# A change to a kernel

A Trainium2 kernel in raw Bass for eight cores. Each change is traced through the code before it is run; then its result is given, and at the end why.

## The inputs

The reference program's inputs, by name, type and shape, before any split over the cores:

~~~text
L0_attn_hidden_states: float32 [8, 2048, 1024]
L0_attn_Wq: float32 [256, 1024]
L0_attn_Wk: float32 [256, 1024]
L0_attn_Wv: float32 [1024, 1024]
L0_attn_Wo: float32 [1024, 1024]
L0_attn_g_weight: float32 [64]
L0_ffn_W1: float32 [4096, 1024]
L0_ffn_b1: float32 [4096]
L0_ffn_W2: float32 [1024, 4096]
L0_ffn_b2: float32 [1024]
~~~

## The kernel

This version passes the check below. Parts that the changes do not touch are left out, as marked.

~~~python
import contextlib
import math
import numpy as np
import concourse.bass as bass
import concourse.mybir as mybir
from concourse.bass_utils import run_bass_kernel_spmd
F32 = mybir.dt.float32
BF16 = mybir.dt.bfloat16
AF = mybir.ActivationFunctionType
ALU = mybir.AluOpType
AX = mybir.AxisListType.X
T = 2048
D = 1024
E = 64
FF = 4096
NT = 16
KD = 8
NI = 32
NJ = 32
SC = 1.0 / math.sqrt(32.0)
BI = 4.0 / math.sqrt(32.0)
KB = 1024
SBUF_BASE = 16512
EMPTIED_BY = {"q": "D", "k": "D", "qk": "D", "qg": "A", "qv": "AD", "s": "A",
              "vk": "AD", "v": "A", "kx": "A", "q2": "A", "vv": "A", "v1": "A", "t": "A",
              "wo": "D", "th": "D"}
TH_SLOT = 26
def ln_tile(i):
    return {0: 5, 1: 6, 2: 8, 3: 9}.get(i, i + 7 if i <= 8 else None)
LN_LATE = {0: 4, 2: 7, 4: 10}
def turned_first(i):
    t = ln_tile(i - 1) if i else None
    return () if t is None else (t,)
def turned_late(i):
    return (LN_LATE[i],) if i in LN_LATE else ()
def own_unit(n):
    if 16 <= n < 28:
        return ("kx", n)
    return ("v", n) if n % 16 == 15 else ("vk", n)
def side_unit(i):
    B, ph = i // 4, i % 4
    if i < 16:
        base = 16 + 4 * (B - 1)
        if B == 0:
            return (None, None, ("qk", 1), ("qg", 1))[ph]
        return (("vv", base), ("qk", B + 1), ("qv", B + 1), ("v1", base + 3))[ph]
    elif B < 7 and ph in (1, 2):
        return (("qk", "qg")[ph - 1], B + 1)
    return None
def side_value(B):
    return 16 + 4 * (B - 2) + 2
def value_unit(n):
    if not 16 <= n < 28:
        return own_unit(n)
    m, r = divmod(n - 16, 4)
    return (("vv", n), ("vv", n - 1), ("qv", m + 2), ("v1", n))[r]
def square_unit(B):
    return ("qv" if 2 <= B <= 4 else "qg", B)
N_FIRST = 17
N_SETUP = 26
# ... lines 61 to 79 left out
UNITS = unit_table()
UID = {u: n for n, u in enumerate(UNITS)}
A_DONE = []
D_DONE = []
# ... lines 84 to 86 left out
PAIR_NO = [(n - UID[("s", 31)]) % 2 for n in range(len(UNITS))]
# ... lines 88 to 91 left out
LAST_ON_PAIR = [max([m for m in range(n) if PAIR_NO[m] == PAIR_NO[n]], default=None)
                for n in range(len(UNITS))]
LOADS = [("a1", n) for n in range(16)] + [("t1", n) for n in range(12)]
# ... lines 95 to 97 left out
LID = {x: n for n, x in enumerate(LOADS)}
STG = [n % 2 for n in range(28)] + [None] * (len(LOADS) - 28)
# ... lines 100 to 103 left out
ORD = [STG[:n + 1].count(STG[n]) for n in range(len(LOADS))]
GP_Q = {3: 1, 6: 2, 10: 3, 14: 4, 18: 5, 22: 6, 26: 7}
GP_LOADS = {8: [0, 1], 25: [16], 26: [17], 30: [18]}
# ... lines 107 to 110 left out
T_PE = 4
# ... lines 112 to 114 left out
def updates(i):
    return i + 1 if i < 15 else i
NU = 16
NG = 2 * NU
PRODUCTS = ("P1", "P7", "P5", "P6", "P2", "P4", "P3")
def up_order():
    order = []
    for g in range(NG):
        for name in PRODUCTS:
            if name not in ("P7", "P4"):
                order.append((g, name))
            elif g >= 2:
                order.append((g - 1, name))
        if g == 0:
            order += [(0, "P7"), (0, "P4")]
    return order + [(NG - 1, "P7"), (NG - 1, "P4")]
UP_NO = {x: n + 1 for n, x in enumerate(up_order())}
DOWN_NO = {}
for _q in (0, 1):
    for _b in ("C11", "C12", "C21", "C22"):
        DOWN_NO[(_q, _b)] = len(DOWN_NO) + 1
for _q in range(2, 8):
    for _b in ("P1", "P5", "P6", "P2", "P7", "P3", "P4"):
        DOWN_NO[(_q, _b)] = len(DOWN_NO) + 1
OUT = []
for _q in range(8):
    _a, _b = 8 * (_q // 4) + _q % 4, 8 * (_q // 4) + 4 + _q % 4
    if _q < 2:
        OUT += [("C11", _a, 0), ("C12", _a, 1), ("C21", _b, 0), ("C22", _b, 1)]
    else:
        OUT += [("C11", _a, 0), ("C22", _b, 1), ("C12", _a, 1), ("C21", _b, 0)]
def out_no(q, name):
    return 4 * q + [x[0] for x in OUT[4 * q:4 * q + 4]].index(name)
LAST_OF = {"C11": "P2", "C22": "P7", "C12": "P3", "C21": "P4"}
ROW_SUM_AT = {21: "T1", 23: "T2", 25: "T4", 27: "T3"}
SIGN_AT = {20: 0, 22: 1, 24: 2, 26: 3, 28: 4, 29: 5, 30: 6, 31: 7}
def build_program():
    nc = bass.Bass("TRN2", target_bir_lowering=False)
    x_d = nc.dram_tensor("x", [T, D], F32, kind="ExternalInput").ap()
    wqk_d = nc.dram_tensor("wqk", [2, 128, KD, 256], F32, kind="ExternalInput").ap()
    wv_d = nc.dram_tensor("wv", [2, KD, 128, 512], F32, kind="ExternalInput").ap()
    wo_d = nc.dram_tensor("wo", [KD, 2, 128, 512], F32, kind="ExternalInput").ap()
    g_d = nc.dram_tensor("g128", [128, 1], F32, kind="ExternalInput").ap()
    w1_d = nc.dram_tensor("w1r", [16, 4, 128, 512], F32, kind="ExternalInput").ap()
    b1_d = nc.dram_tensor("b1r", [128, 32], F32, kind="ExternalInput").ap()
    w2_d = nc.dram_tensor("w2r", [16, 4, 128, 512], F32, kind="ExternalInput").ap()
    b2_d = nc.dram_tensor("b2r", [1, D], F32, kind="ExternalInput").ap()
    out_d = nc.dram_tensor("out", [T, D], F32, kind="ExternalOutput").ap()
    res_scr = nc.dram_tensor("res_scr", [T, D], F32, kind="Internal").ap()
    h_scr = nc.dram_tensor("h_scr", [NJ, 128, 4, 256], BF16, kind="Internal").ap()
    def at(name, shape, dt, off_kb):
        return nc.alloc_sbuf_tensor_at(name, shape, dt,
                                       offset=SBUF_BASE + int(off_kb * KB))
# ... lines 168 to 183 left out
    u2 = at("u2", [128, 2, 512], F32, 184)
    stg2 = [at(f"sta{n}", [128, 2048], F32, kb) for n, kb in enumerate((100, 108, 188))]
    w2r_at = (188, 192, 196, 72, 100, 104, 108, 112, 76, 84, 88, 92, 96, 64, 68, 80)
    wr = [at(f"wr{u}", [128, 4, 512], BF16, kb) for u, kb in enumerate(w2r_at)]
    tw = {"T1": at("tw1", [128, 16, 512], BF16, 0),
          "T2": at("tw2", [128, 16, 512], BF16, 16),
          "T4": at("tw4", [128, 16, 512], BF16, 48)}
    hS = {"S1": at("hS1", [128, 16, 128], BF16, 200),
          "S2": at("hS2", [128, 16, 128], BF16, 184),
          "S4": at("hS4", [128, 16, 128], BF16, 32)}
    ds5 = at("ds5", [128, 512], F32, 180)
    du2 = at("du2", [128, 512], F32, 182)
    res = at("res", [128, 4, 512], F32, 36)
    xs = at("xs", [128, 2, 512], F32, 44)
    rst = at("rst", [128, 3, D], F32, 64)
    wqk = at("wqk_sb", [128, 2, KD, 256], BF16, 76)
    wv = at("wv_sb", [128, 2, KD, 512], BF16, 84)
    xr = at("xr", [128, 4, D], F32, 60)
    xn_tm = at("xn_tm", [128, 2, D], BF16, 200)
    ident = at("ident", [128, 128], BF16, 196.25)
    hio = at("hio", [128, 8], F32, 48.25)
    htmp = at("htmp", [128, 8], F32, 48.5)
    hmask = at("hmask", [128, 8], F32, 48.75)
    wo = at("wo_sb", [128, KD, D], BF16, 100)
    yT = at("yT", [128, NT, KD, 128], BF16, 116)
    qblk = at("qblk", [128, 2, 8, 512], BF16, 148)
# ... lines 210 to 223 left out
    KX = at("KX", [128, 8, 64], BF16, 196.5)
# ... lines 225 to 231 left out
    C_G, C_EPS, C_BI, C_Z, C_O, C_J = 0, 1, 2, 3, 4, 12
# ... lines 233 to 235 left out
    C_ST = 80
    C_MV = 104
    C_SD = 108
    C_RC = 110
    C_SS = 112
    C_SR = 128
    C_RI = 144
    C_ONES = 256
    def cc(col, n=1):
        return consts[:, col:col + n]
    nc.const_aps.register(F32, 0.0, cc(C_Z))
    nc.const_aps.register(F32, 1.0, cc(C_O))
    pSS = nc.alloc_psum_tensor("pSS", [128, 1024], F32)
    pST = nc.alloc_psum_tensor("pST", [128, 1024], F32)
    pY = nc.alloc_psum_tensor("pY", [128, 1024], F32)
    pW = nc.alloc_psum_tensor("pW", [128, 1024], F32)
    def set_of(g):
        return (pSS, pST) if g == 0 or g % 2 else (pW, pY)
    def set_before(g):
        return {0: None, 1: 0, 2: None}.get(g, g - 2)
    def up_bank(g, name):
        v, w = set_of(g)
        return {"C11": v[:, 0:512], "C12": v[:, 512:1024],
                "C21": w[:, 0:512], "C22": w[:, 512:1024]}[name]
    def down_bank(q, name):
        v, w = (pSS, pST) if q % 2 else (pW, pY)
        return {"C11": v[:, 0:512], "C12": v[:, 512:1024],
                "C21": w[:, 0:512], "C22": w[:, 512:1024]}[name]
    def h_part(q, u, par, half):
        return hP[u // 8][:, q % 4, 2 * (u % 8) + par, half, :]
    def h_parts(q, jh, par, half):
        return hP[jh][:, q % 4, par:16:2, half, :]
    def bank(key, half=0):
        t = (pSS, pW, pY)[PAIR_NO[UID[key]]]
        return t[:, 512 * half:512 * half + 512]
    def banks(key):
        return (pSS, pW, pY)[PAIR_NO[UID[key]]][:]
    ctx = contextlib.ExitStack()
    def S(name):
        return ctx.enter_context(nc.semaphore(name))
    class Ring:
        def __init__(self, name, k):
            self.s = [S(f"{name}{n}") for n in range(k)]
        def inc(self, dma, i):
            dma.then_inc(self.s[i % len(self.s)], 16)
        def wait_done(self, e, i):
            e.wait_ge(self.s[i % len(self.s)], 16 * (i // len(self.s) + 1))
    dC = S("dC"); dB2 = S("dB2"); dX = Ring("dX", 4); dA2 = Ring("dA2", 3)
    dQK = [S("dQK0"), S("dQK1")]; dV0 = [S("dV0a"), S("dV0b")]; dV1 = [S("dV1a"), S("dV1b")]; dWO = S("dWO")
    dQS = S("dQS"); dQP = S("dQP"); dQR = S("dQR"); dYT = Ring("dYT", 2); dXS = Ring("dXS", 2)
    dRS = Ring("dRS", 3); dRL = Ring("dRL", 4); dO = Ring("dO", 4)
    dL = [S(f"dL{n}") for n in range(6)]
    sIO = S("sIO"); gMK = S("gMK"); sMS = S("sMS"); sSU = S("sSU")
    sLB = S("sLB"); sLA = S("sLA"); sLS = S("sLS"); sLR = S("sLR"); sXN = S("sXN")
    pWU = S("pWU"); pYD = S("pYD"); pU = S("pU")
    pTH = S("pTH"); pT = S("pT"); pP = S("pP"); pD = S("pD"); pDU = S("pDU")
    aT = S("aT"); aW = S("aW"); aYS = S("aYS"); aRS = S("aRS"); aS0 = S("aS0")
    sA1 = S("sA1"); sA1D = S("sA1D"); sA2 = [S("sA2a"), S("sA2d")]; sSG = S("sSG"); sRW = S("sRW"); aG = S("aG")
    aSD = S("aSD"); aS5 = S("aS5"); aU2 = S("aU2")
    aDS = S("aDS"); aD5 = S("aD5"); aDU = S("aDU")
    dQM = S("dQM"); dW = S("dW"); dKF = S("dKF"); dRD = S("dRD"); dRC = S("dRC")
    dNM = S("dNM"); dS1 = S("dS1"); sTR = S("sTR"); sTH = S("sTH"); sTC = S("sTC")
    sWOG = S("sWOG"); sT1 = S("sT1"); sT2 = S("sT2"); sTA = S("sTA")
    dRB = S("dRB"); dRX = S("dRX"); dOE = S("dOE"); dRU = S("dRU")
    dC12 = S("dC12"); dC22 = S("dC22"); sTS = S("sTS")
    sWA = S("sWA"); sWS = S("sWS"); sTW = S("sTW"); sTWA = S("sTWA"); sHA = S("sHA")
    sH = {"S1": S("sH1"), "S2": S("sH2"), "S3": S("sH3"), "S4": S("sH4")}
    dHS = [S("dHS0"), S("dHS1")]; dHL = Ring("dHL", 8)
    def load_done(e, key):
        n = LID[key]
        e.wait_ge(dL[STG[n]], 16 * ORD[n])
    def unit_filled(e, key):
        e.wait_ge(pWU, UID[key] + 1)
    def unit_emptied(e, key):
        if "A" in EMPTIED_BY[key[0]]:
            e.wait_ge(aW, A_DONE[UID[key]])
        if "D" in EMPTIED_BY[key[0]]:
            e.wait_ge(dW, D_DONE[UID[key]])
    def bank_free(e, key):
        m = LAST_ON_PAIR[UID[key]]
        if m is not None:
            unit_emptied(e, UNITS[m])
    def q_ready(e, B):
        unit_emptied(e, ("qk" if B else "q", B))
    def k_ready(e, B):
        unit_emptied(e, ("qk" if B else "k", B))
    TURN = (pW, pSS, pST, pY)
    def product(e, g, name):
        e.wait_ge(pP, UP_NO[(g, name)])
    def down_product(e, q, name):
        e.wait_ge(pD, DOWN_NO[(q, name)])
    def evicted(e, q, name):
        e.wait_ge(dOE, out_no(q, name) + 1)
    def turned(e, t):
        if t < T_PE:
            e.wait_ge(aT, t + 1)
        else:
            unit_emptied(e, ("t", t))
    Q_SHARE = 4
    def values(n):
        return v2[:, n - 16, :] if 16 <= n < 28 else vk[:, n % 2, 0:512]
    def q_block(e, B, heads, done):
        q_ready(e, B)
        for h in heads:
            e.dma_start(out=qblk[16 * h:16 * h + 16, B % 2, h, :],
                        in_=qkT[16 * h:16 * h + 16, B % 2, 0, :]).then_inc(done, 16)
    def sync_stream(e):
        def x_in(t):
            dX.inc(e.dma_start(out=xr[:, t % 4, :],
                               in_=x_d[t * 128:(t + 1) * 128, :]), t)
        def x_next(t):
            e.wait_ge(sXN, t + 1)
            if t == 0:
                e.wait_ge(dQK[0], 16)
            elif t <= 2:
                e.wait_ge(dV0[t - 1], 16)
            if t + 4 < NT:
                x_in(t + 4)
# ... lines 354 to 357 left out
        def q_raw(B):
            q_ready(e, B)
            for g in range(2):
                e.dma_start(out=qf1[64:128, B % 2, g, :],
                            in_=qkT[64 * g:64 * g + 64, B % 2, 0, :]).then_inc(dQR, 16)
        def y_out(i):
            e.wait_ge(dNM, i + 1)
            if i >= 2:
                dYT.wait_done(e, i - 2)
            dYT.inc(e.dma_start(
                out=yT[:, i % 16, 4 * (i // 16):4 * (i // 16) + 4, :],
                in_=ytm[:, i % 2, :].rearrange("p (b i) -> p b i", b=4, i=128),
                transpose=True), i)
        def res_out(c):
            unit_emptied(e, ("wo", 16 + c))
            dRS.inc(e.dma_start(out=res_scr[c * 128:(c + 1) * 128, :],
                                in_=rst[:, c % 3, :]), c)
# ... lines 375 to 395 left out
        def a2_in(n):
            if n >= 3:
                e.wait_ge(sA2[(n - 3) % 2], (n - 3) // 2 + 1)
            else:
                unit_filled(e, ("wo", 31))
            dA2.inc(e.dma_start(
                out=stg2[n % 3][:].rearrange("p (m f) -> p m f", m=4, f=512),
                in_=w2_d[n].rearrange("m p f -> p m f")), n)
        for n in range(16):
            a2_in(n)
        def res_in(n):
            name, t, dh = OUT[n]
            if n >= 4:
                dO.wait_done(e, n - 4)
            dRL.inc(e.dma_start(out=res[:, n % 4, :],
                                in_=res_scr[t * 128:(t + 1) * 128,
                                            dh * 512:(dh + 1) * 512]), n)
            if n >= 2:
                e.wait_ge(dRX, n - 1)
            dXS.inc(e.dma_start(out=xs[:, n % 2, :],
                                in_=x_d[t * 128:(t + 1) * 128,
                                        dh * 512:(dh + 1) * 512]), n)
        e.wait_ge(sT2, 16)
        for c in range(13, 16):
            dRS.wait_done(e, c)
        for n in range(32):
            res_in(n)
        for n in range(28, 32):
            dO.wait_done(e, n)
    def gp_stream(e):
        e.iota(tio[:].rearrange("p a b -> p (a b)"), [[1, 128]], base=0,
               channel_multiplier=-1,
               allow_small_or_imprecise_dtypes=True).then_inc(sIO, 1)
        e.iota(hio[:], [[-16, 8]], base=0, channel_multiplier=1,
               allow_small_or_imprecise_dtypes=True).then_inc(sIO, 1)
# ... lines 431 to 448 left out
        def wo_in(n):
            e.dma_start(
                out=wo[:, 2 * n:2 * n + 2, :].rearrange("p k (h f) -> p (k h) f",
                                                        h=2, f=512),
                in_=wo_d[2 * n:2 * n + 2].rearrange("k h p f -> p (k h) f")
            ).then_inc(dWO, 16)
        def load(n):
            kind, u = LOADS[n]
            before = [m for m in range(n) if STG[m] == STG[n]]
            if before:
                was, wu = LOADS[before[-1]]
                if was == "a1" and wu in A1_DVE:
                    e.wait_ge(sA1D, A1_DVE.index(wu) + 1)
                elif was == "a1":
                    e.wait_ge(sA1, A1_ACT.index(wu) + 1)
                else:
                    e.wait_ge({"t1": sT1, "t2": sT2}[was], wu + 1)
            if kind == "t2" and u < 2:
                e.wait_ge(sA2[1], 7 + u)
            if kind == "t2" and u in (8, 9):
                product(e, NG - 1, "P4")
            src = w1_d[u] if kind in ("a1", "t1") else w2_d[u]
            e.dma_start(out=stg[STG[n]][:].rearrange("p (m f) -> p m f", m=4, f=512),
                        in_=src.rearrange("m p f -> p m f")).then_inc(dL[STG[n]], 16)
        for i in range(NI):
            am = Am[:, i % 2, :, :]
# ... lines 475 to 481 left out
            if i in GP_Q:
                q_block(e, GP_Q[i], range(8 - Q_SHARE, 8), dQP)
            if i in (4, 5, 6, 10):
                wo_in({4: 0, 5: 1, 6: 2, 10: 3}[i])
# ... lines 486 to 489 left out
            for n in GP_LOADS.get(i, []):
                load(n)
        for n in range(19, len(LOADS)):
            load(n)
        for par in range(2):
            e.wait_ge(dHS[par], 16 * NU)
        for q in range(4):
            down_product(e, q, "C22" if q < 2 else "P4")
            for jh in range(2):
                dHL.inc(e.dma_start(
                    out=hP[jh][:, q, :, :, :].rearrange("p j h t -> p j (h t)"),
                    in_=h_scr[16 * jh:16 * jh + 16, :, q, :].rearrange(
                        "j p x -> p j x")), 2 * q + jh)
    def vec_stream(e):
        su = [0]
        def pub(ins):
            su[0] += 1
            ins.then_inc(sSU, 1)
        def fence():
            e.wait_ge(sSU, su[0])
        def ln_a(t):
            dX.wait_done(e, t)
            s6 = C_ST + 12 * (t % 2)
            e.bn_stats(cc(s6, 6), xr[:, t % 4, 0:512]).then_inc(sLB, 1)
            e.bn_stats(cc(s6 + 6, 6), xr[:, t % 4, 512:1024]).then_inc(sLB, 1)
            e.wait_ge(sLB, 2 * t + 2)
            e.bn_aggr(cc(C_MV + 2 * (t % 2), 2), cc(s6, 12)).then_inc(sLA, 1)
        def ln_b(t):
            e.wait_ge(sLS, t + 1)
            e.reciprocal(cc(C_RC + t % 2), cc(C_SD + t % 2)).then_inc(sLR, 1)
            if t >= T_PE + 2:
                unit_filled(e, ("t", t - 2))
            elif t >= 2:
                e.wait_ge(pT, t - 1)
            e.wait_ge(sLR, t + 1)
            e.tensor_scalar(xn_tm[:, t % 2, :], xr[:, t % 4, :],
                            cc(C_MV + 2 * (t % 2)), cc(C_RC + t % 2),
                            ALU.subtract, ALU.mult).then_inc(sXN, 1)
# ... lines 528 to 587 left out
        def empty_first(kind, half):
            unit_filled(e, (kind, 0))
            e.tensor_copy(qkT[:, 0, half, :], bank((kind, 0))).then_inc(dW, 1)
        def empty_qk(B):
            unit_filled(e, ("qk", B))
            e.tensor_copy(qkT[:, B % 2, :, :].rearrange("p a t -> p (a t)"),
                          banks(("qk", B))).then_inc(dW, 1)
        def empty_kx(n):
            key = own_unit(n)
            if key[0] == "vk":
                unit_filled(e, key)
                e.tensor_copy(vk[:, n % 2, 512:1024], bank(key, 1)).then_inc(dW, 1)
        def empty_v(B):
            unit_filled(e, ("qv", B))
            e.tensor_copy(values(side_value(B)), bank(("qv", B), 1)).then_inc(dW, 1)
# ... lines 603 to 634 left out
        def rms_and_scale(i):
            b = i % 2
            e.wait_ge(aRS, i + 1)
            ri = cc(C_RI + 8 * b, 8)
            e.reciprocal(ri, cc(C_SR + 8 * b, 8)).then_inc(dRC, 1)
            if i >= 2:
                dYT.wait_done(e, i - 2)
            e.wait_ge(dRC, i + 1)
            e.tensor_tensor(
                ytm[:, b, :].rearrange("p (h f) -> p h f", h=8, f=E),
                pY[:, 512 * b:512 * b + 512].rearrange("p (h f) -> p h f", h=8, f=E),
                ri.unsqueeze(2).broadcast_to([128, 8, E]), ALU.mult).then_inc(dNM, 1)
        def square_sums(i):
            b = i % 2
            e.wait_ge(aYS, i + 1)
            e.tensor_reduce(cc(C_SS + 8 * b, 8),
                            ysq[:].rearrange("p (h f) -> p h f", h=8, f=E),
                            AX, ALU.add).then_inc(dRD, 1)
        def empty_wo(i):
            c = i - 16
            unit_filled(e, ("wo", i))
            if c >= 3:
                dRS.wait_done(e, c - 3)
            if c == 0:
                e.wait_ge(dB2, 16)
            e.tensor_tensor(rst[:, c % 3, :], banks(("wo", i)), b2bc[:],
                            ALU.add).then_inc(dW, 1)
        def abs_sum(key, col):
            load_done(e, key)
            e.tensor_reduce(cc(col), stg[STG[LID[key]]][:], AX, ALU.add,
                            apply_absolute_value=True).then_inc(sA1D, 1)
        def sum_part(i):
            if i in A1_SLOT and A1_SLOT.index(i) in A1_DVE:
                n = A1_SLOT.index(i)
                abs_sum(("a1", n), C_A1 + n)
        def abs_sum2(n):
            dA2.wait_done(e, n)
            e.tensor_reduce(cc(C_A2 + n), stg2[n % 3][:], AX, ALU.add,
                            apply_absolute_value=True).then_inc(sA2[1], 1)
        def threshold(src, n, col):
            e.tensor_scalar(cc(C_TH), src, 1.0 / (FF * D), 1e-8, ALU.mult,
                            ALU.max).then_inc(sTH, 1)
            e.wait_ge(sTH, n + 1)
            e.tensor_scalar(cc(col), cc(C_TH), 0.5, None, ALU.mult).then_inc(sTC, 1)
            e.tensor_scalar(cc(col + 1), cc(C_TH), -0.5, None,
                            ALU.mult).then_inc(sTC, 1)
            e.wait_ge(sTC, 2 * n + 2)
        tern = [0]
        def ternary(dst, key, col, done, part=slice(0, 2048)):
            load_done(e, key)
            src = stg[STG[LID[key]]][:, part]
            dst = dst[:, part]
            e.tensor_single_scalar(dst, src, cc(col + 1), ALU.is_lt).then_inc(sTA, 1)
            tern[0] += 1
            e.wait_ge(sTA, tern[0])
            last = e.scalar_tensor_tensor(dst, src, cc(col), dst, ALU.is_gt,
                                          ALU.subtract)
            if part.stop == 2048:
                last.then_inc(done, 1)
        def ternary1(u, part=slice(0, 2048)):
            if u == 1:
                unit_filled(e, own_unit(31))
            if u == 2:
                for c in (13, 14, 15):
                    dRS.wait_done(e, c)
            if u >= 3:
                product(e, 2 * (u - 3) + 1, "P4")
            ternary(w1c[u % 3][:, 0:4, :].rearrange("p m f -> p (m f)"),
                    ("t1", u), C_T1, sT1, part)
        def sums1(u):
            w = w1c[u % 3]
            e.wait_ge(sT1, u + 1)
            e.tensor_tensor(w[:, 4, :], w[:, 2, :], w[:, 3, :], ALU.add).then_inc(sWA, 1)
            e.wait_ge(sWA, 2 * u + 1)
            e.tensor_tensor(w[:, 5, :], w[:, 4, :], w[:, 0, :],
                            ALU.subtract).then_inc(sWA, 1)
            e.tensor_tensor(w[:, 2, :], w[:, 0, :], w[:, 2, :], ALU.subtract)
            e.wait_ge(sWA, 2 * u + 2)
            e.tensor_tensor(w[:, 6, :], w[:, 1, :], w[:, 5, :],
                            ALU.subtract).then_inc(sWS, 1)
        def ternary2(u):
            load_done(e, ("t2", u))
            e.wait_ge(sSG, u + 1)
            dst = wr[u][:].rearrange("p j f -> p (j f)")
            e.scalar_tensor_tensor(dst, stg[STG[LID[("t2", u)]]][:], cc(C_T2), dst,
                                   ALU.is_gt, ALU.min).then_inc(sT2, 1)
        def row_sum(name, p):
            a, b = slice(8 * p, 8 * p + 4), slice(8 * p + 4, 8 * p + 8)
# ... lines 723 to 739 left out
        def add12(g):
            product(e, g, "P3")
            e.wait_ge(aU2, g + 1)
            b = up_bank(g, "C12")
            e.tensor_tensor(b, b, u2[:, g % 2, :], ALU.add).then_inc(dC12, 1)
        def add22(g):
            product(e, g, "P7")
            e.wait_ge(aS5, g + 1)
            m = set_before(g)
            if m is not None:
                e.wait_ge(aG, 2 * m + 2)
            e.tensor_tensor(up_bank(g, "C22"), up_bank(g, "C21"), s5[:, g % 2, :],
                            ALU.add).then_inc(dC22, 1)
        empty_first("q", 0)
        q_ready(e, 0)
# ... lines 755 to 760 left out
        for i in range(NI):
            B = i // 4
# ... lines 763 to 809 left out
            if i == TH_SLOT - 1:
                e.wait_ge(sA1, len(A1_ACT))
                e.wait_ge(sA1D, len(A1_DVE))
                e.tensor_reduce(cc(C_S1), cc(C_A1, 16), AX, ALU.add).then_inc(sTR, 1)
            if i == TH_SLOT:
                unit_filled(e, ("th", 0))
# ... lines 816 to 832 left out
        for g in range(2, NG):
# ... lines 834 to 845 left out
            if g == 18:
                e.wait_ge(sA2[0], 8)
                e.wait_ge(sA2[1], 8)
                e.tensor_reduce(cc(C_S2), cc(C_A2, 16), AX, ALU.add).then_inc(sTR, 1)
            if g == 19:
                e.wait_ge(pTH, 1)
# ... lines 852 to 855 left out
        add12(NG - 1)
        def sums2(u, name):
            t1, t2, t4 = (tw[k][:, u, :] for k in ("T1", "T2", "T4"))
            w = wr[u]
            if name == "T1":
                e.wait_ge(sT2, u + 1)
                e.tensor_tensor(t1, w[:, 1, :], w[:, 0, :], ALU.subtract).then_inc(sTWA, 1)
            elif name == "T2":
                e.wait_ge(sTWA, u + 1)
                e.tensor_tensor(t2, w[:, 3, :], t1, ALU.subtract).then_inc(sTW, 1)
            elif name == "T3":
                if u == NU - 1:
                    down_product(e, 1, "C22")
                else:
                    e.wait_ge(pDU, u + 1)
                e.tensor_tensor(w[:, 1, :], w[:, 3, :], w[:, 1, :],
                                ALU.subtract).then_inc(sTW, 1)
            else:
                e.tensor_tensor(t4, w[:, 2, :], t2, ALU.subtract).then_inc(sTW, 1)
        hs = [0]
        def own_sum(ins):
            hs[0] += 1
            ins.then_inc(sHA, 1)
# ... lines 879 to 902 left out
        for u in range(len(SIGN_AT), NU):
            ternary2(u)
            while done < 2 * (u - 7):
                sums2(done, "T1")
                sums2(done, "T2")
                done += 1
        for name in ("S1", "S2", "S3", "S4"):
            sums_h(2, name)
        for u in range(NU):
            sums2(u, "T4")
        def out_part(n):
            q = n // 4
            name, t, dh = OUT[n]
            r = res[:, n % 4, :]
            dRL.wait_done(e, n)
            dXS.wait_done(e, n)
            e.tensor_tensor(r, r, xs[:, n % 2, :], ALU.add).then_inc(dRX, 1)
            e.wait_ge(dRX, n + 1)
            if q >= 2 and name == "C22":
                e.wait_ge(aD5, q - 1)
                e.tensor_tensor(r, r, ds5[:], ALU.add).then_inc(dRU, 1)
                e.wait_ge(dRU, 2 * (q - 2) + 1)
            if q >= 2 and name == "C12":
                e.wait_ge(aDU, q - 1)
                e.tensor_tensor(r, r, du2[:], ALU.add).then_inc(dRU, 1)
                e.wait_ge(dRU, 2 * (q - 2) + 2)
            down_product(e, q, name if q < 2 else LAST_OF[name])
            src = "C21" if q >= 2 and name == "C22" else name
            e.tensor_tensor(r, down_bank(q, src), r, ALU.add).then_inc(dOE, 1)
        for n in range(4):
            out_part(n)
        for u in range(NU):
            sums2(u, "T3")
        for n in range(4, 8):
            out_part(n)
        for q in range(2, 8):
            more = q + 1 < 8
            if more:
                sums_h(q + 1, "S1")
# ... lines 942 to 949 left out
    def sca_stream(e):
        e.wait_ge(sSU, 4)
        e.activation(cc(C_J), cc(C_Z), AF.Sqrt)
        def ln_sqrt(t):
            e.wait_ge(sLA, t + 1)
            e.activation(cc(C_SD + t % 2), cc(C_MV + 2 * (t % 2) + 1), AF.Sqrt,
                         bias=cc(C_EPS)).then_inc(sLS, 1)
        def empty_own(n):
            key = own_unit(n)
            unit_filled(e, key)
            if key[0] in ("vk", "v"):
                ins = e.copy(vk[:, n % 2, 0:512], bank(key))
            else:
                ins = e.copy(vk[:, n % 2, 512:1024], bank(key))
            ins.then_inc(aW, 1)
        def empty_turned(t):
            unit_filled(e, ("t", t))
            e.copy(xnT[:, t, :, :].rearrange("p k f -> p (k f)"),
                   banks(("t", t))).then_inc(aW, 1)
        def features_q(n):
            unit_filled(e, ("q2", n))
            e.activation(qf0[:, n % 2, :, :].rearrange("p h f -> p (h f)"),
                         banks(("q2", n)), AF.Square).then_inc(aW, 1)
# ... lines 973 to 985 left out
        def rms_sqrt(i):
            e.wait_ge(dRD, i + 1)
            e.activation(cc(C_SR + 8 * (i % 2), 8), cc(C_SS + 8 * (i % 2), 8), AF.Sqrt,
                         scale=1.0 / E, bias=cc(C_EPS)).then_inc(aRS, 1)
        def abs_sum(key, col, done):
            load_done(e, key)
            buf = stg[STG[LID[key]]][:]
            e.activation(buf, buf, AF.Abs, accum_out=cc(col)).then_inc(done, 1)
        def sum_part(i):
            if i in A1_SLOT and A1_SLOT.index(i) in A1_ACT:
                n = A1_SLOT.index(i)
                abs_sum(("a1", n), C_A1 + n, sA1)
        def turn_out(t):
            e.wait_ge(pT, t + 1)
            e.copy(xnT[:, t, :, :].rearrange("p k f -> p (k f)"),
                   TURN[t][:]).then_inc(aT, 1)
# ... lines 1002 to 1044 left out
        def seed(g):
            product(e, g, "P1")
            if g == 2:
                unit_emptied(e, ("wo", 30))
            elif g:
                e.wait_ge(aG, 2 * set_before(g) + 2)
            e.copy(up_bank(g, "C21"), up_bank(g, "C11")).then_inc(aSD, 1)
        def keep5(g):
            product(e, g, "P5")
            if g >= 2:
                e.wait_ge(dC22, g - 1)
            e.copy(s5[:, g % 2, :], up_bank(g, "C12")).then_inc(aS5, 1)
        def keep_u2(g):
            product(e, g, "P6")
            if g >= 2:
                e.wait_ge(dC12, g - 1)
            e.copy(u2[:, g % 2, :], up_bank(g, "C21")).then_inc(aU2, 1)
        def gelu(g, par):
            u, p = g // 2, g % 2
# ... lines 1064 to 1078 left out
        def abs_sum2(n):
            dA2.wait_done(e, n)
            buf = stg2[n % 3][:]
            e.activation(buf, buf, AF.Abs, accum_out=cc(C_A2 + n)).then_inc(sA2[0], 1)
        def sign2(u):
            load_done(e, ("t2", u))
            if u == 0:
                e.wait_ge(sTC, 4)
                e.wait_ge(sA2[0], 8)
                e.wait_ge(sA2[1], 8)
            if u == 3:
                for c in (13, 14, 15):
                    dRS.wait_done(e, c)
            if u in (4, 5):
                e.wait_ge(sT2, 4)
            elif u in (6, 7):
                e.wait_ge(sT2, 3)
            elif u >= 8:
                product(e, NG - 1, "P4")
            if u == 15:
                for par in range(2):
                    e.wait_ge(dHS[par], 16 * NU)
            e.activation(wr[u][:].rearrange("p j f -> p (j f)"),
                         stg[STG[LID[("t2", u)]]][:], AF.Sign,
                         bias=cc(C_T2)).then_inc(sSG, 1)
        def spill(g, par):
            if g % 2:
                e.wait_ge(aG, 2 * g + 1 + par)
                e.dma_start(out=h_scr[g - 1 + par].rearrange("p k x -> p (k x)"),
                            in_=hst[:, par, :]).then_inc(dHS[par], 16)
        def final_out(n):
            name, t, dh = OUT[n]
            e.wait_ge(dOE, n + 1)
            dO.inc(e.dma_start(out=out_d[t * 128:(t + 1) * 128,
                                         dh * 512:(dh + 1) * 512],
                               in_=res[:, n % 4, :]), n)
        seed(0)
        keep5(0)
        rms_sqrt(31)
        e.wait_ge(dC, 32)
        keep_u2(0)
        gelu(0, 0)
# ... lines 1121 to 1137 left out
        spill(NG - 1, 0)
        gelu(NG - 1, 1)
        spill(NG - 1, 1)
        for u in range(len(SIGN_AT), NU):
            sign2(u)
        for n in range(4):
            final_out(n)
        for q in range(2, 8):
            if q > 2:
                final_out(4 * q - 1)
            down_product(e, q, "P1")
            evicted(e, q - 2, "C21")
            e.copy(down_bank(q, "C21"), down_bank(q, "C11")).then_inc(aDS, 1)
            down_product(e, q, "P5")
            if q > 2:
                evicted(e, q - 1, "C22")
            else:
                e.wait_ge(dC22, NG)
            e.copy(ds5[:], down_bank(q, "C12")).then_inc(aD5, 1)
            down_product(e, q, "P6")
            if q > 2:
                evicted(e, q - 1, "C12")
            else:
                e.wait_ge(dC22, NG)
            e.copy(du2[:], down_bank(q, "C21")).then_inc(aDU, 1)
            for n in range(4 if q == 2 else 4 * q, 4 * q + 3):
                final_out(n)
        final_out(31)
    def ten_stream(e):
        def proj_q_or_k(dst, B, o):
            hf, t0 = B // 4, 4 * (B % 4)
            for kd in range(KD):
                mm = e.matmul(dst, wqk[:, hf, kd, o:o + 128],
                              xnT[:, t0:t0 + 4, kd, :],
                              start=(kd == 0), stop=(kd == KD - 1))
            return mm
        def proj_v(dst, n):
            hf, c = n // 16, n % 16
            for sem in (dV0, dV1)[hf]:
                e.wait_ge(sem, 16)
            turned(e, c)
            for kd in range(KD):
                mm = e.matmul(dst, xnT[:, c, kd, :], wv[:, hf, kd, :],
                              start=(kd == 0), stop=(kd == KD - 1))
            return mm
# ... lines 1183 to 1195 left out
        def spread_q(n):
            key = ("q2", n)
            B, c4 = n // 4, n % 4
            bank_free(e, key)
            q_ready(e, B)
            for h in range(8):
                mm = e.matmul(banks(key)[:, 128 * h:128 * h + 128],
                              L0[:, h, :, :].rearrange("p o i -> p (o i)"),
                              qkT[:, B % 2, 0, 128 * c4:128 * c4 + 128],
                              start=True, stop=True)
            mm.then_inc(pWU, 1)
        def turn(dst, t):
            e.wait_ge(sXN, t + 1)
            for kd in range(KD):
                mm = e.matmul(dst[:, 128 * kd:128 * kd + 128],
                              xn_tm[:, t % 2, 128 * kd:128 * kd + 128], ident[:],
                              start=True, stop=True)
            return mm
        def turn_unit(t):
            bank_free(e, ("t", t))
            turn(banks(("t", t)), t).then_inc(pWU, 1)
        def first(kind, o):
            key = (kind, 0)
            if kind == "q":
                e.wait_ge(dQK[0], 16)
                for t in range(4):
                    turned(e, t)
            proj_q_or_k(bank(key), 0, o).then_inc(pWU, 1)
# ... lines 1224 to 1245 left out
        def scores(i):
# ... lines 1247 to 1249 left out
            if c4 == 0:
                if B == 0:
                    e.wait_ge(dQM, 8)
                else:
                    e.wait_ge(dQS, 16 * (8 - Q_SHARE) * B)
                    e.wait_ge(dQP, 16 * Q_SHARE * B)
                k_ready(e, B)
            for n in range(2):
# ... lines 1258 to 1263 left out
        def y_before(i):
# ... lines 1265 to 1274 left out
            if c4 == 0 or i % 16 == 1:
                unit_emptied(e, square_unit(B))
                e.wait_ge(dQR, 32 * (B + 1))
            e.wait_ge(aS0, updates(i - 1))
            e.wait_ge(dS1, updates(i - 1))
# ... lines 1280 to 1288 left out
        def y_within(i):
            b = i % 2
            yb = pY[:, 512 * b:512 * b + 512]
            e.wait_ge(gMK, i + 1)
            for h in range(8):
                mm = e.matmul(yb[:, E * h:E * h + E], Am[:, b, h, :],
                              values(i)[:, E * h:E * h + E], start=False, stop=True,
                              skip_group_check=True)
            mm.then_inc(pYD, 1)
# ... lines 1298 to 1312 left out
        def proj_out(i):
# ... lines 1314 to 1317 left out
            else:
                bank_free(e, key)
            dYT.wait_done(e, i)
            e.wait_ge(sWOG, KD)
            for dh in range(2):
# ... lines 1323 to 1370 left out
        def up(g, name):
            u, p = g // 2, g % 2
            m = set_before(g)
            if name == "P1":
                e.wait_ge(sT1, u + 1)
                if g == 0:
                    unit_emptied(e, ("s", 31))
                elif g == 2:
                    unit_emptied(e, ("wo", 31))
                else:
                    e.wait_ge(aG, 2 * m + 1)
            elif name == "P5":
                e.wait_ge(sWS, u + 1)
                if g < 2:
                    e.wait_ge(sTS, 4 * g + 4)
            elif name == "P4":
                e.wait_ge(dC22, g + 1)
            elif name == "P6":
                e.wait_ge(aSD, g + 1)
            elif name == "P3":
                e.wait_ge(aS5, g + 1)
            elif name == "P7":
                e.wait_ge(aU2, g + 1)
            elif name == "P2" and g == 19:
                e.wait_ge(aG, 2 * m + 2)
                e.wait_ge(sTR, 2)
                e.matmul(up_bank(g, "C22")[:, 0:1], consts[:, C_ONES:C_ONES + 128],
                         cc(C_S2), start=True, stop=True).then_inc(pTH, 1)
            dst = up_bank(g, {"P1": "C11", "P2": "C11", "P5": "C12", "P3": "C12",
                              "P6": "C21", "P7": "C21", "P4": "C21"}[name])
            blk = {"P1": 0, "P2": 1, "P3": 6, "P4": 3, "P5": 4, "P6": 5, "P7": 2}[name]
            a, b = slice(8 * p, 8 * p + 4), slice(8 * p + 4, 8 * p + 8)
            for kd in range(4):
                if name == "P1":
                    rows = xnT[:, a, kd, :]
                elif name == "P2":
                    rows = xnT[:, a, 4 + kd, :]
                elif name == "P3":
                    rows = xnT[:, b, 4 + kd, :]
                elif name == "P7":
                    rows = xnT[:, b, kd, :]
                else:
                    rows = tx[({"P5": "T1", "P6": "T2", "P4": "T4"}[name], p)][:, :, kd, :]
                mm = e.matmul(dst, w1c[u % 3][:, blk, 128 * kd:128 * kd + 128], rows,
                              start=(kd == 0 and name in ("P1", "P5")),
                              stop=(kd == 3), skip_group_check=True)
            mm.then_inc(pP, 1)
# ... lines 1418 to 1430 left out
        def plain(q, u):
            e.wait_ge(sT2, u + 1)
            if u == 0:
                e.wait_ge(aG, 2 * NG - 2 + 2 * q)
            for par in range(2):
                for half in range(2):
                    for dh in range(2):
                        name = (("C11", "C12"), ("C21", "C22"))[half][dh]
                        mm = e.matmul(down_bank(q, name), h_part(q, u, par, half),
# ... lines 1440 to 1442 left out
                                      skip_group_check=True)
                        if u == NU - 1 and par == 1:
                            mm.then_inc(pD, 1)
            if q == 1 and u < NU - 1:
                mm.then_inc(pDU, 1)
        for blk in range(4):
            for q in range(2):
                for u in range(4 * blk, 4 * blk + 4):
                    plain(q, u)
                    if q == 0 and u == 0:
                        up(NG - 1, "P4")
        def down(q, name):
            if name == "P1":
                evicted(e, q - 2, "C11")
                if q >= 4:
                    for jh in range(2):
                        dHL.wait_done(e, 2 * (q - 4) + jh)
            elif name == "P5":
                evicted(e, q - 2, "C12")
                e.wait_ge(sH["S1"], q - 1)
            elif name == "P6":
                e.wait_ge(aDS, q - 1)
                e.wait_ge(sH["S2"], q - 1)
            elif name == "P7":
                e.wait_ge(aDU, q - 1)
                e.wait_ge(sH["S3"], q - 1)
            elif name == "P3":
                e.wait_ge(aD5, q - 1)
                e.wait_ge(sH["S4"], q - 1)
            elif name == "P4":
                evicted(e, q, "C22")
            dst = down_bank(q, {"P1": "C11", "P2": "C11", "P5": "C12", "P3": "C12",
                                "P6": "C21", "P7": "C21", "P4": "C21"}[name])
            for u in range(NU):
                if q == 2 and name in ("P6", "P7", "P4"):
                    e.wait_ge(sTW, u + 1 + {"P6": 0, "P4": 16, "P7": 32}[name])
                elif q == 2 and name == "P5":
                    e.wait_ge(sTWA, u + 1)
                cols = {"P1": wr[u][:, 0, :], "P2": wr[u][:, 2, :], "P3": wr[u][:, 3, :],
                        "P7": wr[u][:, 1, :], "P5": tw["T1"][:, u, :],
                        "P6": tw["T2"][:, u, :], "P4": tw["T4"][:, u, :]}[name]
                rows = {"P1": h_part(q, u, 0, 0), "P2": h_part(q, u, 1, 0),
                        "P4": h_part(q, u, 1, 1), "P7": h_part(q, u, 0, 1),
                        "P5": hS["S1"][:, u, :], "P6": hS["S2"][:, u, :],
                        "P3": hS["S4"][:, u, :]}[name]
                mm = e.matmul(dst, rows, cols,
                              start=(u == 0 and name in ("P1", "P5")),
                              stop=(u == NU - 1), skip_group_check=True)
            mm.then_inc(pD, 1)
# ... lines 1492 to 1502 left out
def kernel(L0_attn_hidden_states, L0_attn_Wq, L0_attn_Wk, L0_attn_Wv,
           L0_attn_Wo, L0_attn_g_weight, L0_ffn_W1, L0_ffn_b1, L0_ffn_W2,
           L0_ffn_b2):
    def f32(a):
        return np.asarray(a, dtype=np.float32)
    def packed(a):
        return np.ascontiguousarray(a)
# ... lines 1510 to 1514 left out
    wo = packed(f32(L0_attn_Wo).T.reshape(KD, 128, 2, 512).transpose(0, 2, 1, 3))
    g128 = packed(np.tile(f32(L0_attn_g_weight), 2).reshape(128, 1))
# ... lines 1517 to 1527 left out
    res = run_bass_kernel_spmd(nc, in_maps, core_ids=list(range(8)))
# ... lines 1529 to 1532 left out
~~~

## The check

Each version is built for the chip and then run in the instruction-level simulator with its race detector on. The run must end, and the outputs must be finite and agree with the reference within bounds. A version can fail by a data race, a semaphore race, a deadlock, NaN or inf, wrong values, a read of memory that it has not written, or a refusal by the build. The simulator fills memory that was never written with NaN and refuses most reads of bytes that still belong to an earlier tile.

## Change 1, to the kernel above

~~~diff
--- before.py
+++ after.py
@@ -143,6 +143,8 @@
         OUT += [("C11", _a, 0), ("C12", _a, 1), ("C21", _b, 0), ("C22", _b, 1)]
     else:
         OUT += [("C11", _a, 0), ("C22", _b, 1), ("C12", _a, 1), ("C21", _b, 0)]
+COPIED = [n for n in range(32) if n // 4 not in (1, 7)]
+COPY_NO = {n: k + 1 for k, n in enumerate(COPIED)}
 def out_no(q, name):
     return 4 * q + [x[0] for x in OUT[4 * q:4 * q + 4]].index(name)
 LAST_OF = {"C11": "P2", "C22": "P7", "C12": "P3", "C21": "P4"}
@@ -193,8 +195,8 @@
           "S4": at("hS4", [128, 16, 128], BF16, 32)}
     ds5 = at("ds5", [128, 512], F32, 180)
     du2 = at("du2", [128, 512], F32, 182)
-    res = at("res", [128, 4, 512], F32, 36)
-    xs = at("xs", [128, 2, 512], F32, 44)
+    ob = at("ob", [128, 4, 512], F32, 36)
+    ld = [at(f"ld{n}", [128, 512], F32, kb) for n, kb in enumerate((205.5, 44, 46))]
     rst = at("rst", [128, 3, D], F32, 64)
     wqk = at("wqk_sb", [128, 2, KD, 256], BF16, 76)
     wv = at("wv_sb", [128, 2, KD, 512], BF16, 84)
@@ -282,8 +284,8 @@
             e.wait_ge(self.s[i % len(self.s)], 16 * (i // len(self.s) + 1))
     dC = S("dC"); dB2 = S("dB2"); dX = Ring("dX", 4); dA2 = Ring("dA2", 3)
     dQK = [S("dQK0"), S("dQK1")]; dV0 = [S("dV0a"), S("dV0b")]; dV1 = [S("dV1a"), S("dV1b")]; dWO = S("dWO")
-    dQS = S("dQS"); dQP = S("dQP"); dQR = S("dQR"); dYT = Ring("dYT", 2); dXS = Ring("dXS", 2)
-    dRS = Ring("dRS", 3); dRL = Ring("dRL", 4); dO = Ring("dO", 4)
+    dQS = S("dQS"); dQP = S("dQP"); dQR = S("dQR"); dYT = Ring("dYT", 2); dLD = Ring("dLD", 3)
+    dRS = Ring("dRS", 3); dO = Ring("dO", 4); dOF = Ring("dOF", 4)
     dL = [S(f"dL{n}") for n in range(6)]
     sIO = S("sIO"); gMK = S("gMK"); sMS = S("sMS"); sSU = S("sSU")
     sLB = S("sLB"); sLA = S("sLA"); sLS = S("sLS"); sLR = S("sLR"); sXN = S("sXN")
@@ -292,11 +294,11 @@
     aT = S("aT"); aW = S("aW"); aYS = S("aYS"); aRS = S("aRS"); aS0 = S("aS0")
     sA1 = S("sA1"); sA1D = S("sA1D"); sA2 = [S("sA2a"), S("sA2d")]; sSG = S("sSG"); sRW = S("sRW"); aG = S("aG")
     aSD = S("aSD"); aS5 = S("aS5"); aU2 = S("aU2")
-    aDS = S("aDS"); aD5 = S("aD5"); aDU = S("aDU")
+    aDS = S("aDS"); aE = S("aE"); aD5 = S("aD5"); aDU = S("aDU")
     dQM = S("dQM"); dW = S("dW"); dKF = S("dKF"); dRD = S("dRD"); dRC = S("dRC")
     dNM = S("dNM"); dS1 = S("dS1"); sTR = S("sTR"); sTH = S("sTH"); sTC = S("sTC")
     sWOG = S("sWOG"); sT1 = S("sT1"); sT2 = S("sT2"); sTA = S("sTA")
-    dRB = S("dRB"); dRX = S("dRX"); dOE = S("dOE"); dRU = S("dRU")
+    dRB = S("dRB"); dRA = S("dRA"); dOE = S("dOE"); dRU = S("dRU")
     dC12 = S("dC12"); dC22 = S("dC22"); sTS = S("sTS")
     sWA = S("sWA"); sWS = S("sWS"); sTW = S("sTW"); sTWA = S("sTWA"); sHA = S("sHA")
     sH = {"S1": S("sH1"), "S2": S("sH2"), "S3": S("sH3"), "S4": S("sH4")}
@@ -326,6 +328,12 @@
         e.wait_ge(pD, DOWN_NO[(q, name)])
     def evicted(e, q, name):
         e.wait_ge(dOE, out_no(q, name) + 1)
+    def bank_left(e, q, name):
+        n = out_no(q, name)
+        if n in COPY_NO:
+            e.wait_ge(aE, COPY_NO[n])
+        else:
+            e.wait_ge(dOE, n + 1)
     def turned(e, t):
         if t < T_PE:
             e.wait_ge(aT, t + 1)
@@ -339,6 +347,12 @@
         for h in heads:
             e.dma_start(out=qblk[16 * h:16 * h + 16, B % 2, h, :],
                         in_=qkT[16 * h:16 * h + 16, B % 2, 0, :]).then_inc(done, 16)
+    def final_out(e, n):
+        name, t, dh = OUT[n]
+        e.wait_ge(dOE, n + 1)
+        (dO if n < 28 else dOF).inc(
+            e.dma_start(out=out_d[t * 128:(t + 1) * 128, dh * 512:(dh + 1) * 512],
+                        in_=ob[:, n % 4, :]), n if n < 28 else n - 28)
     def sync_stream(e):
         def x_in(t):
             dX.inc(e.dma_start(out=xr[:, t % 4, :],
@@ -403,25 +417,24 @@
                 in_=w2_d[n].rearrange("m p f -> p m f")), n)
         for n in range(16):
             a2_in(n)
-        def res_in(n):
-            name, t, dh = OUT[n]
-            if n >= 4:
-                dO.wait_done(e, n - 4)
-            dRL.inc(e.dma_start(out=res[:, n % 4, :],
-                                in_=res_scr[t * 128:(t + 1) * 128,
-                                            dh * 512:(dh + 1) * 512]), n)
-            if n >= 2:
-                e.wait_ge(dRX, n - 1)
-            dXS.inc(e.dma_start(out=xs[:, n % 2, :],
-                                in_=x_d[t * 128:(t + 1) * 128,
-                                        dh * 512:(dh + 1) * 512]), n)
-        e.wait_ge(sT2, 16)
+        def term_in(m):
+            name, t, dh = OUT[m // 2]
+            if m in (1, 2):
+                e.wait_ge(sT2, 16)
+            if m >= 3:
+                e.wait_ge(dOE if (m - 3) % 2 else dRA, (m - 3) // 2 + 1)
+            src = (res_scr, x_d)[m % 2]
+            dLD.inc(e.dma_start(out=ld[m % 3][:],
+                                in_=src[t * 128:(t + 1) * 128,
+                                        dh * 512:(dh + 1) * 512]), m)
+        unit_emptied(e, ("wo", 31))
         for c in range(13, 16):
             dRS.wait_done(e, c)
-        for n in range(32):
-            res_in(n)
-        for n in range(28, 32):
-            dO.wait_done(e, n)
+        for m in range(64):
+            term_in(m)
+        for n in range(4):
+            dO.wait_done(e, 24 + n)
+            dOF.wait_done(e, n)
     def gp_stream(e):
         e.iota(tio[:].rearrange("p a b -> p (a b)"), [[1, 128]], base=0,
                channel_multiplier=-1,
@@ -493,13 +506,19 @@
             load(n)
         for par in range(2):
             e.wait_ge(dHS[par], 16 * NU)
-        for q in range(4):
+        def h_back(q):
             down_product(e, q, "C22" if q < 2 else "P4")
             for jh in range(2):
                 dHL.inc(e.dma_start(
                     out=hP[jh][:, q, :, :, :].rearrange("p j h t -> p j (h t)"),
                     in_=h_scr[16 * jh:16 * jh + 16, :, q, :].rearrange(
                         "j p x -> p j x")), 2 * q + jh)
+        for n in range(28):
+            final_out(e, n)
+            if n in (5, 7):
+                h_back((n - 5) // 2)
+            if n in (11, 15):
+                h_back(n // 4)
     def vec_stream(e):
         su = [0]
         def pub(ins):
@@ -913,11 +932,16 @@
         def out_part(n):
             q = n // 4
             name, t, dh = OUT[n]
-            r = res[:, n % 4, :]
-            dRL.wait_done(e, n)
-            dXS.wait_done(e, n)
-            e.tensor_tensor(r, r, xs[:, n % 2, :], ALU.add).then_inc(dRX, 1)
-            e.wait_ge(dRX, n + 1)
+            r = ob[:, n % 4, :]
+            if n in COPY_NO:
+                e.wait_ge(aE, COPY_NO[n])
+            else:
+                dO.wait_done(e, n - 4)
+                dLD.wait_done(e, 2 * n)
+                dLD.wait_done(e, 2 * n + 1)
+                e.tensor_tensor(r, ld[2 * n % 3][:], ld[(2 * n + 1) % 3][:],
+                                ALU.add).then_inc(dRA, 1)
+                e.wait_ge(dRA, n + 1)
             if q >= 2 and name == "C22":
                 e.wait_ge(aD5, q - 1)
                 e.tensor_tensor(r, r, ds5[:], ALU.add).then_inc(dRU, 1)
@@ -926,13 +950,20 @@
                 e.wait_ge(aDU, q - 1)
                 e.tensor_tensor(r, r, du2[:], ALU.add).then_inc(dRU, 1)
                 e.wait_ge(dRU, 2 * (q - 2) + 2)
-            down_product(e, q, name if q < 2 else LAST_OF[name])
-            src = "C21" if q >= 2 and name == "C22" else name
-            e.tensor_tensor(r, down_bank(q, src), r, ALU.add).then_inc(dOE, 1)
+            if n in COPY_NO:
+                dLD.wait_done(e, 2 * n)
+                e.tensor_tensor(r, r, ld[2 * n % 3][:], ALU.add).then_inc(dRA, 1)
+                e.wait_ge(dRA, n + 1)
+                dLD.wait_done(e, 2 * n + 1)
+                e.tensor_tensor(r, r, ld[(2 * n + 1) % 3][:], ALU.add).then_inc(dOE, 1)
+            else:
+                down_product(e, q, name if q < 2 else LAST_OF[name])
+                src = "C21" if q >= 2 and name == "C22" else name
+                e.tensor_tensor(r, down_bank(q, src), r, ALU.add).then_inc(dOE, 1)
         for n in range(4):
             out_part(n)
-        for u in range(NU):
-            sums2(u, "T3")
+            for u in range(4 * n, 4 * n + 4):
+                sums2(u, "T3")
         for n in range(4, 8):
             out_part(n)
         for q in range(2, 8):
@@ -1106,12 +1137,16 @@
                 e.wait_ge(aG, 2 * g + 1 + par)
                 e.dma_start(out=h_scr[g - 1 + par].rearrange("p k x -> p (k x)"),
                             in_=hst[:, par, :]).then_inc(dHS[par], 16)
-        def final_out(n):
-            name, t, dh = OUT[n]
-            e.wait_ge(dOE, n + 1)
-            dO.inc(e.dma_start(out=out_d[t * 128:(t + 1) * 128,
-                                         dh * 512:(dh + 1) * 512],
-                               in_=res[:, n % 4, :]), n)
+        def copy_out(n):
+            q = n // 4
+            name = OUT[n][0]
+            down_product(e, q, name if q < 2 else LAST_OF[name])
+            if n >= 4:
+                dO.wait_done(e, n - 4)
+            else:
+                e.wait_ge(sT2, 16)
+            src = "C21" if q >= 2 and name == "C22" else name
+            e.copy(ob[:, n % 4, :], down_bank(q, src)).then_inc(aE, 1)
         seed(0)
         keep5(0)
         rms_sqrt(31)
@@ -1141,12 +1176,10 @@
         for u in range(len(SIGN_AT), NU):
             sign2(u)
         for n in range(4):
-            final_out(n)
+            copy_out(n)
         for q in range(2, 8):
-            if q > 2:
-                final_out(4 * q - 1)
             down_product(e, q, "P1")
-            evicted(e, q - 2, "C21")
+            bank_left(e, q - 2, "C21")
             e.copy(down_bank(q, "C21"), down_bank(q, "C11")).then_inc(aDS, 1)
             down_product(e, q, "P5")
             if q > 2:
@@ -1160,9 +1193,11 @@
             else:
                 e.wait_ge(dC22, NG)
             e.copy(du2[:], down_bank(q, "C21")).then_inc(aDU, 1)
-            for n in range(4 if q == 2 else 4 * q, 4 * q + 3):
-                final_out(n)
-        final_out(31)
+            for n in range(4 * q, 4 * q + 4):
+                if q < 7:
+                    copy_out(n)
+                else:
+                    final_out(e, n)
     def ten_stream(e):
         def proj_q_or_k(dst, B, o):
             hf, t0 = B // 4, 4 * (B % 4)
@@ -1453,12 +1488,12 @@
                         up(NG - 1, "P4")
         def down(q, name):
             if name == "P1":
-                evicted(e, q - 2, "C11")
+                bank_left(e, q - 2, "C11")
                 if q >= 4:
                     for jh in range(2):
                         dHL.wait_done(e, 2 * (q - 4) + jh)
             elif name == "P5":
-                evicted(e, q - 2, "C12")
+                bank_left(e, q - 2, "C12")
                 e.wait_ge(sH["S1"], q - 1)
             elif name == "P6":
                 e.wait_ge(aDS, q - 1)
@@ -1470,7 +1505,7 @@
                 e.wait_ge(aD5, q - 1)
                 e.wait_ge(sH["S4"], q - 1)
             elif name == "P4":
-                evicted(e, q, "C22")
+                bank_left(e, q, "C22")
             dst = down_bank(q, {"P1": "C11", "P2": "C11", "P5": "C12", "P3": "C12",
                                 "P6": "C21", "P7": "C21", "P4": "C21"}[name])
             for u in range(NU):
~~~

### Trace

1. The hunks in order.
 - `COPIED` is every n in 0..31 outside q=1 and q=7; `COPY_NO` numbers them 1..24.
 - `res`/`xs` become `ob` (36 to 44 KB) and `ld` at 205.5, 44 and 46 KB, 2 KB each.
 - Semaphores: `dXS`, `dRL` and `dRX` go; `dLD` (3), `dOF` (4), `aE` and `dRA` come.
 - `bank_left` waits on `aE` for copied n, else on `dOE`. `final_out` becomes shared.
 - sync: `term_in(m)` for 64 loads replaces `res_in`.
 - gpsimd: stores n=0..27, with `h_back` after n=5, 7, 11 and 15.
 - vector: `out_part` has two forms, and `sums2(u,"T3")` is interleaved with n=0..3.
 - scalar: `copy_out`; stores only n=28..31.
 - tensor: P1, P5 and P4 wait through `bank_left`.

2. Addresses. `ob` 36..44, ld1 44..46 and ld2 46..48 cover exactly the old `res` and `xs`. ld0 ends at 207.5 KB: 16512 + 212480 = 228992 bytes, below 224 KiB = 229376, so it fits. `consts` is used through column 256+128 = 384, which is 1536 bytes; its address is left out, as are other tiles near 205.5. The printed `hS1` and `xn_tm` end at 204. The first write to ld0 follows `unit_emptied(e, ("wo", 31))`; whether a later tile lies there cannot be read off the printed lines.

3. Is the 36..48 region free at the first write? `copy_out(0)` to `copy_out(3)` take `e.wait_ge(sT2, 16)`, and m=1 and m=2 take it too; the removed loads took the same wait before DMA wrote those bytes. ACT's own `sign2` reads precede on ACT, and each is counted in `sSG` before the matching `sT2`. The writes are behind the readers that the printed lines show.

4. Does `term_in` overwrite a term still being read? m=3 (slot 0) waits `dRA` 1, the add that reads term 0. m=4 waits `dOE` 1, the add that reads term 1. m=11: m-3=8 is even, so `dRA` 5, given by n=4, which reads terms 8 and 9 together. m=12: `dOE` 5, later than that add. m=63: m-3=60, `dRA` 31, from n=30. Every n increments `dRA` once and `dOE` once on DVE. Closed for both forms.

5. Can those loads block? n needs terms 2n and 2n+1, which wait for `dOE` n-1 and `dRA` n. Both come from earlier outputs, also for n=4 (terms 8 and 9 wait `dOE` 3 and `dRA` 4). For a copied n, `dRA` n+1 is given before term 2n+1 is waited for. There is no cycle.

6. Is a `dLD` wait met by another load's increments? The Trainium skill warns that two DMAs in flight on one semaphore may satisfy a wait early. Here load m+3 is issued only after a DVE add that followed `wait_done(m)`, so each of the three semaphores has one load in flight.

7. Is `res_scr` complete at term 0? `dRS` waits for c=13, 14, 15 stand on slots 1, 2, 0, at 80, 80 and 96, covering all 16 stores.

8. `ob` slots. n=4 is written by DVE after `dO.wait_done(e, 0)`; n=8 by ACT after `dO` 4; n=27 after `dO` 23; n=28 by DVE after `dO` 24. Each store waits `dOE` n+1, the last write to the slot. A store n+4 is issued after `dOE` n+5, which follows somebody's wait on `dO` n, so one store is in flight per semaphore. n=28..31 go on `dOF` from ACT, apart from the gpsimd stores. Sync waits 24..27 and all four `dOF`. Closed.

9. `out_part` on DVE. The copied form reads `r` after `aE` `COPY_NO[n]`, adds `ds5` or `du2` with a `dRU` wait, then a term with a `dRA` wait, then the last term. Every same-engine read of `r` follows a semaphore wait, which the Trainium skill requires for VectorE. `dRU` keeps 2(q-2)+1 at C22 and +2 at C12, matching the order C11, C22, C12, C21. Operands are fp32 in SBUF on full partitions.

10. PSUM. `copy_out` runs after `down_product` of the bank's last product. q=0: C11 is `pD` 1, in pW, while PE fills pSS and pST for q=1. P1 of q=2 waits `aE` 1, P5 `aE` 2, ACT's C21 copy `aE` 3 (n=2). For q=2, C22 is taken from the C21 bank after P7 (n=9, `COPY_NO` 6); P4 then writes C21 after `aE` 6. C12 is copied after P3, C21 after P4.

11. Correction to check: `bank_left` covers only the bank read, so what of `ds5` and `du2`? ACT still uses `evicted(e, q - 1, "C22")` and `"C12"` before overwriting them, and those are full `dOE` counts after the DVE adds. q=3 needs banks of q=1, which DVE reads: n=4..7 are not copied, so `bank_left` gives `dOE` 5, 7 and 8. For q=7, P4 waits `dOE` 30. Two engines do not meet on one bank.

12. Can ACT stall PE for ever? P4 of q=2 needs `copy_out(9)`, which needs `dO` 5: gpsimd's store 5, `dOE` 6, which needs `pD` of q=1 only. For q=3, `copy_out(13)` needs `dO` 9; DVE's n=9 needs `aE` 6, `aD5` 1 and its terms. ACT's `evicted(2,"C22")` in q=3 needs n=9, also behind it. The parts of `sums_h` and of the DVE loop left out are not guessed at; the waits added to out parts point to earlier products.

13. gpsimd order. `h_back(0)` comes after store 5 and waits `pD` 4; `h_back(1)` after store 7 and waits `pD` 8; `h_back(2)` after store 11 and waits P4 of q=2; `h_back(3)` after store 15. P1 of q=4 waits `dHL` 0 and 1. Store 5 needs nothing of q=4, store 11 nothing of q=6, store 15 nothing of q=7. `dHL` indices 2q+jh stay 0..7, and the `dHS` waits remain in front.

14. T3 interleaving. `sums2(u,"T3")` still waits `pDU` u+1, or `pD` 8 at u=15, before altering `w[:,1,:]`. It remains after all T4, so `sTW` still counts 16, 32, 48. `out_part(0)` now needs `aE` 1, which needs q=0's products; PE does not wait for T3 until P7 of q=2. No cycle arises.

15. Forecast. No printed line leaves a fault: the sums are the same with another order of addition. The riskiest new access is P4 writing the C21 bank while C22 is still wanted; `bank_left(e, q, "C22")` on `aE` closes it. What stays open is who else owns 205.5 KB, in lines left out. A pass is expected.

Verdict before the run: it passes the check (chance of passing: 85 in 100).

### Result

The version passed the check. It also gave the right result on a Trainium2 chip.

## Why change 1 passed

A near version deadlocked:

~~~text
DeadlockException: Deadlock detected!
simulate(): machine quiescent with 5 timeline(s) still parked — deadlock:
  Core 0: SP is stuck at I-528 (EventSemaphore): dO0 (Sem127) is 112 and must be >= 128. Everything found on this core that adds to it has run; PL I-8814 (DMACopy, kernel.py:354) is the last in program order.
  Core 0: PE is stuck at I-8829 (EventSemaphore, just after kernel.py:1525): barrier_Pool_Activation_PE_DVE_SP_release (Sem97) is 0 and must be >= 1. PL I-8836 (EventSemaphore) would add 4, but comes 1 instruction after I-8835, where PL is stuck.
[cut]
~~~

From that version to this one:

~~~diff
--- before.py
+++ after.py
@@ -436,6 +436,4 @@
             dO.wait_done(e, 24 + n)
             dOF.wait_done(e, n)
-        for n in range(28, 32):
-            dO.wait_done(e, n)
     def gp_stream(e):
         e.iota(tio[:].rearrange("p a b -> p (a b)"), [[1, 128]], base=0,
~~~

The easiest place to break was the end of `sync_stream`, because the stores now use two rings. `final_out` puts n = 0..27 on `dO` and n = 28..31 on `dOF`, with `n - 28` as index. Each `dO` semaphore therefore receives seven stores, 7 × 16 = 112. The last waits fit that: `dO.wait_done(e, 24 + n)` asks 16 × (24 // 4 + 1) = 112, and `dOF.wait_done(e, n)` asks 16.

The near version still had `for n in range(28, 32): dO.wait_done(e, n)` after them. Index 28 asks `dO0` for 16 × 8 = 128, a store that had moved to `dOF`. The message says exactly this: SP at I-528, `dO0` 112, must be >= 128, everything that adds to it has run, and the Pool's I-8814 is the last. The parked PE barrier follows from the tail release (likely the Pool waits for SP). Deleting the two lines is the whole difference.

The rule is arithmetic in the code: a `Ring` wait can be met only by stores put on that ring. Slots stay safe since each write of `ob` for n >= 4 waits for store n - 4 on `dO`, and each store waits for `dOE` n + 1.

The trace in hindsight. Step 8 decided it: it followed both rings and the final waits, where the near version hung, though without counting 112. Step 11 is false in "`dOE` 5, 7 and 8": q=1 is ordered C11, C12, C21, C22, so `bank_left` waits 5, 6 and 7. Step 12 is false in "which needs `pD` of q=1 only": `out_part(5)` also waits `dO` 1 and terms 10 and 11. Step 9 is false in "Operands are fp32 in SBUF" for n = 4..7 and 28..31: there the last add reads `down_bank`, a PSUM bank, as one of its two inputs. The conclusions of all three stand. Steps 2, 3 and 12 rested partly on left-out lines; the pass settles in the simulator the doubt about 205.5 KB, and the chip run gave the right result.

To carry over. When stores are split over two semaphore rings, recount every wait on the old ring, the final drain included, against the increments that still go there: here 7 × 16 = 112 for each `dO` semaphore.
